# A change to a kernel

A Trainium2 kernel in Tile for eight cores. Each change is traced through the code before it is run; then its result is given, and at the end why.

## The reference

~~~python
import numpy as np
import jax
import jax.numpy as jnp
def _softmax(x, axis=-1):
    return jax.nn.softmax(x, axis=axis)
def _gelu(x):
    return jax.nn.gelu(x, approximate=True)
def _silu(x):
    return jax.nn.silu(x)
def _sigmoid(x):
    return jax.nn.sigmoid(x)
def _layernorm(x, axis=-1, eps=1e-05):
    m = jnp.mean(x, axis=axis, keepdims=True)
    v = jnp.var(x, axis=axis, keepdims=True)
    return (x - m) / jnp.sqrt(v + eps)
def _scatter_add(tgt, idx, src, axis=0):
    return tgt.at[idx].add(src)
def _segment_sum(src, seg, n):
    return jax.ops.segment_sum(src, seg, n)
kernel_name = 'mk_flamingo_gated_d1_seqx_r4_3b7e6b'
def setup_float32(seed: int=0):
    np.random.seed(seed)
    _w = jnp.asarray
    def _rec_inputs():
        import jax
        import jax.numpy as jnp
        _rk = jax.random.key(0)
        x = 7.22e-05 + 1 * jax.random.normal(jax.random.fold_in(_rk, 1), (32, 112, 256), jnp.float32)
        _lenS = 112 - jax.random.randint(jax.random.fold_in(_rk, 7), (32,), 0, max(1, 112 // 4) + 1, jnp.int32)
        _lenS2 = 375 - jax.random.randint(jax.random.fold_in(_rk, 8), (32,), 0, max(1, 375 // 4) + 1, jnp.int32)
        _ctx_1024P = jax.random.normal(jax.random.fold_in(_rk, 11), (32, 16, 256), jnp.float32)
        _ctx_1024c = jax.random.dirichlet(jax.random.fold_in(_rk, 511), 0.3 * jnp.ones((16,), jnp.float32), (32, 375))
        _ctx_1024t = jnp.einsum('bsk,bkd->bsd', _ctx_1024c, _ctx_1024P)
        _ctx_1024t = _ctx_1024t * jax.lax.rsqrt(jnp.mean(jnp.square(_ctx_1024t)) + 1e-12) * 0.953939
        ctx_1024 = 4.13588e-05 + 0.999923 * (_ctx_1024t + 0.3 * jax.random.normal(jax.random.fold_in(_rk, 611), (32, 375, 256), jnp.float32))
        _g = jax.random.normal(jax.random.fold_in(_rk, 9001), (2, 1), jnp.float32)
        _g = jnp.sign(_g) * jnp.maximum(jnp.abs(_g), 1.0) + (_g == 0) * 1.0
        g_xattn = _g[0]
        g_ffn = _g[1]
        return (x, ctx_1024, g_xattn, g_ffn)
    x, ctx_1024, g_xattn, g_ffn = _rec_inputs()
    def _L0_xattn_setup():
        import jax, jax.numpy as jnp
        import numpy as np
        EMB = 256
        HEADS = 16
        HEAD_DIM = EMB // HEADS
        key = jax.random.key(0)
        ks = jax.random.split(key, 11)
        B, S = (4, 512)
        scale = 1.0 / np.sqrt(EMB)
        inp = {'query': jax.random.normal(ks[0], (B, S, EMB), jnp.float32), 'key': jax.random.normal(ks[1], (B, S, EMB), jnp.float32), 'value': jax.random.normal(ks[2], (B, S, EMB), jnp.float32), 'Wq': jax.random.normal(ks[3], (EMB, EMB), jnp.float32) * scale, 'bq': jnp.zeros((EMB,), jnp.float32), 'Wk': jax.random.normal(ks[4], (EMB, EMB), jnp.float32) * scale, 'bk': jnp.zeros((EMB,), jnp.float32), 'Wv': jax.random.normal(ks[5], (EMB, EMB), jnp.float32) * scale, 'bv': jnp.zeros((EMB,), jnp.float32), 'Wo': jax.random.normal(ks[6], (EMB, EMB), jnp.float32) * scale, 'bo': jnp.zeros((EMB,), jnp.float32)}
        return inp
    _L0_xattn_all = _L0_xattn_setup()
    _L0_xattn_in = {k: v for k, v in _L0_xattn_all.items() if k in ('Wq', 'bq', 'Wk', 'bk', 'Wv', 'bv', 'Wo', 'bo')}
    del _L0_xattn_all
    def _L0_ffn_setup():
        import jax, jax.numpy as jnp
        import numpy as np
        B, S, D = (4, 512, 256)
        E, K = (8, 2)
        H = 352
        key = jax.random.key(0)
        kx, kr, k1, k2, k3 = jax.random.split(key, 5)
        s = 0.02
        return {'x': jax.random.normal(kx, (B, S, D), dtype=jnp.float32), 'w_router': jax.random.normal(kr, (E, D), dtype=jnp.float32) * s, 'w1': jax.random.normal(k1, (E, D, H), dtype=jnp.float32) * s, 'w2': jax.random.normal(k2, (E, H, D), dtype=jnp.float32) * s, 'w3': jax.random.normal(k3, (E, D, H), dtype=jnp.float32) * s}
    _L0_ffn_all = _L0_ffn_setup()
    _L0_ffn_in = {k: v for k, v in _L0_ffn_all.items() if k in ('w_router', 'w1', 'w2', 'w3')}
    del _L0_ffn_all
    return {'x': x, 'ctx_1024': ctx_1024, 'g_xattn': g_xattn, 'g_ffn': g_ffn, 'L0_xattn_Wq': _L0_xattn_in['Wq'], 'L0_xattn_bq': _L0_xattn_in['bq'], 'L0_xattn_Wk': _L0_xattn_in['Wk'], 'L0_xattn_bk': _L0_xattn_in['bk'], 'L0_xattn_Wv': _L0_xattn_in['Wv'], 'L0_xattn_bv': _L0_xattn_in['bv'], 'L0_xattn_Wo': _L0_xattn_in['Wo'], 'L0_xattn_bo': _L0_xattn_in['bo'], 'L0_ffn_w_router': _L0_ffn_in['w_router'], 'L0_ffn_w1': _L0_ffn_in['w1'], 'L0_ffn_w2': _L0_ffn_in['w2'], 'L0_ffn_w3': _L0_ffn_in['w3']}
def reference_float32(x, ctx_1024, g_xattn, g_ffn, L0_xattn_Wq, L0_xattn_bq, L0_xattn_Wk, L0_xattn_bk, L0_xattn_Wv, L0_xattn_bv, L0_xattn_Wo, L0_xattn_bo, L0_ffn_w_router, L0_ffn_w1, L0_ffn_w2, L0_ffn_w3):
    import jax
    import jax.numpy as jnp
    def _L0_xattn_ref(query, key, value, Wq, bq, Wk, bk, Wv, bv, Wo, bo):
        import jax, jax.numpy as jnp
        import numpy as np
        EMB = 256
        HEADS = 16
        HEAD_DIM = EMB // HEADS
        B, S, E = query.shape
        H, D = (HEADS, HEAD_DIM)
        def split_heads(x):
            return x.reshape(B, -1, H, D).transpose(0, 2, 1, 3)
        Q = split_heads(query @ Wq + bq)
        K = split_heads(key @ Wk + bk)
        V = split_heads(value @ Wv + bv)
        scores = jnp.einsum('bhqd,bhkd->bhqk', Q, K) / jnp.sqrt(jnp.float32(D))
        attn = jax.nn.softmax(scores, axis=-1)
        out = jnp.einsum('bhqk,bhkd->bhqd', attn, V)
        out = out.transpose(0, 2, 1, 3).reshape(B, S, E)
        return out @ Wo + bo
    def _L0_ffn_ref(x, w_router, w1, w2, w3):
        import jax, jax.numpy as jnp
        import numpy as np
        B, S, D = (4, 512, 256)
        E, K = (8, 2)
        H = 352
        bsz, seqlen, dim = x.shape
        xf = x.reshape(-1, dim)
        scores = jax.nn.softmax(xf @ w_router.T, axis=-1)
        expert_weights, expert_indices = jax.lax.top_k(scores, K)
        h = jax.nn.silu(jnp.einsum('td,edh->eth', xf, w1)) * jnp.einsum('td,edh->eth', xf, w3)
        y = jnp.einsum('eth,ehd->etd', h, w2)
        y_t = jnp.swapaxes(y, 0, 1)
        sel = jnp.take_along_axis(y_t, expert_indices[:, :, None], axis=1)
        out = jnp.sum(expert_weights[:, :, None] * sel, axis=1)
        return out.reshape(bsz, seqlen, dim)
    x = x + jnp.tanh(g_xattn[0]) * _L0_xattn_ref(_layernorm(x, axis=-1), ctx_1024, ctx_1024, L0_xattn_Wq, L0_xattn_bq, L0_xattn_Wk, L0_xattn_bk, L0_xattn_Wv, L0_xattn_bv, L0_xattn_Wo, L0_xattn_bo)
    x = x + jnp.tanh(g_ffn[0]) * _L0_ffn_ref(_layernorm(x, axis=-1), L0_ffn_w_router, L0_ffn_w1, L0_ffn_w2, L0_ffn_w3)
    return x
_drawn_inputs = setup_float32
def setup_float32(seed=0):
    import zlib
    import numpy as np
    out = dict(_drawn_inputs(seed))
    spreads = {'L0_xattn_bq': (0.0, 0.488),
     'L0_xattn_bk': (0.0, 0.8),
     'L0_xattn_bv': (0.0, 0.1),
     'L0_xattn_bo': (0.0, 0.1)}
    factors = {'L0_ffn_w_router': 8.0, 'L0_ffn_w1': 8.0, 'L0_ffn_w2': 8.0, 'L0_ffn_w3': 8.0}
    for name, (base, spread) in spreads.items():
        noise = np.random.default_rng([zlib.crc32(name.encode()), seed]).standard_normal(out[name].shape)
        drawn = base * np.exp(spread * noise) if base else spread * noise
        out[name] = jnp.asarray(drawn.astype(out[name].dtype))
    for name, factor in factors.items():
        out[name] = (out[name] * factor).astype(out[name].dtype)
    return out
def setup_inputs():
    return {k: jnp.asarray(v).astype(jnp.bfloat16) for k, v in setup_float32(0).items()}
def reference(**inputs):
    out = reference_float32(**{k: v.astype(jnp.float32) for k, v in inputs.items()})
    return jax.tree.map(lambda v: v.astype(jnp.bfloat16), out)
~~~

## The kernel

This version passes the check below.

~~~python
from concourse import bass, mybir
F32 = mybir.dt.float32
BF = mybir.dt.bfloat16
F16 = mybir.dt.float16
I32 = mybir.dt.int32
AF = mybir.ActivationFunctionType
OP = mybir.AluOpType
ET = mybir.EngineType
NB, T, D, KT, KP = 4, 112, 256, 3, 125
E, H = 8, 352
def input_shard_spec():
    c = ("core_a", "core_b", "hbm")
    return {"x": (c, None, None), "ctx_1024": (c, None, None)}
def kernel(tc, ins, outs):
    nc = tc.nc
    x, ctx, out = ins["x"], ins["ctx_1024"], outs[0]
    p = "L0_xattn_"
    with (
        tc.sbuf_pool(name="const", bufs=1) as cst,
        tc.sbuf_pool(name="big", bufs=1) as big,
        tc.sbuf_pool(name="work", bufs=2) as wk,
        tc.sbuf_pool(name="small", bufs=4) as sw,
        tc.psum_pool(name="psS", bufs=2) as psS,
        tc.psum_pool(name="psO", bufs=1) as psO,
        tc.psum_pool(name="psM", bufs=3) as psM,
        tc.manual_schedule(engines={ET.PE, ET.Activation, ET.DVE, ET.Pool, ET.SP}),
    ):
        x_sb = [big.tile([T, D], BF, name=f"x_sb{b}") for b in range(NB)]
        ctx_sb = [big.tile([KP, KT, D], BF, name=f"ctx_sb{b}") for b in range(NB)]
        W = {n: cst.tile([128, 2, D], BF, name=n) for n in ("Wk", "Wq", "Wv", "Wo")}
        rows = cst.tile([1, 4, D], BF, name="rows")
        grow = cst.tile([1, 2], BF, name="grow")
        wr_sb = cst.tile([E, D], BF, name="wr_sb")
        w1 = cst.tile([128, E, 2, H], BF, name="w1")
        w3 = cst.tile([128, E, 2, H], BF, name="w3")
        w2 = cst.tile([128, E, 3, D], BF, name="w2")
        def load_w(q, n):
            q.dma_start(out=W[n][:], in_=ins[p + n].rearrange("(k p) c -> p k c", p=128))
        def load_ctx(q, b):
            q.dma_start(out=ctx_sb[b][:], in_=ctx[b].rearrange("(p k) d -> p k d", k=KT))
        load_ctx(nc.sync, 0)
        nc.scalar.dma_start(out=x_sb[0][:], in_=x[0])
        load_w(nc.sync, "Wk")
        load_w(nc.scalar, "Wq")
        for b in range(1, NB):
            nc.sync.dma_start(out=x_sb[b][:], in_=x[b])
        load_w(nc.sync, "Wv")
        load_ctx(nc.sync, 1)
        load_w(nc.sync, "Wo")
        load_ctx(nc.sync, 2)
        load_ctx(nc.sync, 3)
        for e0 in range(0, E, 2):
            es = slice(e0, e0 + 2)
            nc.sync.dma_start(out=w1[:, es], in_=ins["L0_ffn_w1"][es].rearrange("e (k p) h -> p e k h", p=128))
            nc.sync.dma_start(out=w3[:, es], in_=ins["L0_ffn_w3"][es].rearrange("e (k p) h -> p e k h", p=128))
            if e0 % 4 == 0:
                e4 = slice(e0, e0 + 4)
                for k in range(2):
                    nc.sync.dma_start(out=w2[:, e4, k], in_=ins["L0_ffn_w2"][e4, k * 128:(k + 1) * 128].rearrange("e p c -> p e c"))
                nc.sync.dma_start(out=w2[:96, e4, 2], in_=ins["L0_ffn_w2"][e4, 256:352].rearrange("e p c -> p e c"))
        idb = cst.tile([128, 128], BF, name="idb")
        nc.gpsimd.memset(idb[:], 0.0)
        nc.gpsimd.affine_select(out=idb[:], in_=idb[:], compare_op=OP.not_equal, fill=1.0, base=0,
                                pattern=[[-1, 128]], channel_multiplier=1)
        pi = cst.tile([128, 1], I32, name="pi")
        nc.gpsimd.iota(pi[:], pattern=[[0, 1]], base=0, channel_multiplier=1)
        for i, n in enumerate(("bq", "bk")):
            nc.gpsimd.dma_start(out=rows[:, i], in_=ins[p + n].rearrange("(o c) -> o c", o=1))
        def late_small_loads():
            for i, n in enumerate(("bv", "bo")):
                nc.gpsimd.dma_start(out=rows[:, 2 + i], in_=ins[p + n].rearrange("(o c) -> o c", o=1))
            for i, n in enumerate(("g_xattn", "g_ffn")):
                nc.gpsimd.dma_start(out=grow[:, i:i + 1], in_=ins[n].rearrange("(o c) -> o c", o=1))
            nc.gpsimd.dma_start(out=wr_sb[:], in_=ins["L0_ffn_w_router"][:, :])
        onesb = cst.tile([1, 128], BF, name="onesb")
        nc.vector.memset(onesb[:], 1.0)
        onesf = cst.tile([1, T], F32, name="onesf")
        nc.vector.memset(onesf[:], 1.0)
        mhalf = cst.tile([T, NB], F32, name="mhalf")
        nc.vector.memset(mhalf[:], -0.5)
        warm = cst.tile([1, 2], F32, name="warm")
        nc.scalar.activation(warm[:], onesf[:, :2], AF.Exp)
        ctxT = big.tile([128, 2, NB, KT, 128], BF, name="ctxT")
        nc.vector.memset(ctxT[:, :, :, :, KP:], 0.0)
        idh = cst.tile([128, 128], F16, name="idh")
        nc.vector.tensor_copy(idh[:], idb[:])
        nc.vector.tensor_scalar(pi[:], pi[:], 4, 3, OP.arith_shift_right, OP.bitwise_and)
        msk = cst.tile([128, 4], F32, name="msk")
        for v in range(4):
            nc.vector.tensor_scalar(msk[:, v:v + 1], pi[:], float(v), None, OP.is_equal)
        mskq = cst.tile([128, 4], F32, name="mskq")
        nc.vector.tensor_scalar(mskq[:], msk[:], 0.25, None, OP.mult)
        kT = big.tile([128, 2, NB, KT, 128], BF, name="kT")
        V = big.tile([128, NB, KT, 16, 17], BF, name="V")
        qm = [big.tile([128, 2, 4, T], F16, name=f"qm{b}") for b in range(NB)]
        P = [[big.tile([128, 16 * T + 16], BF, name=f"P{i}{k}") for k in range(KT)] for i in range(2)]
        xb = big.tile([T, NB, D], F32, name="xb")
        x1 = big.tile([T, NB, D], F32, name="x1")
        xfT = big.tile([128, 2, NB, T], F16, name="xfT")
        gate = big.tile([T, NB, E], F32, name="gate")
        wrT = cst.tile([128, 2, E], BF, name="wrT")
        mine = big.tile([T, NB, D], BF, name="mine")
        cols = cst.tile([128, 4], F32, name="cols")
        bqm = cst.tile([128, 2, 4], F32, name="bqm")
        tg = cst.tile([128, 2], F32, name="tg")
        def ln_stats(src, n, tag):
            st = wk.tile([T, n, 6], F32, name="st" + tag)
            mv = wk.tile([T, n, 2], F32, name="mv" + tag)
            for i in range(n):
                nc.vector.bn_stats(st[:, i], src[i])
                nc.vector.bn_aggr(mv[:, i], st[:, i])
            rs = wk.tile([T, n], F32, name="rs" + tag)
            nc.gpsimd.tensor_scalar(rs[:], mv[:, :, 1], 1e-5, None, OP.add)
            nc.gpsimd.tensor_tensor(rs[:], rs[:], mhalf[:, :n], OP.pow)
            return mv, rs
        def ln_apply(dst, src, mv, rs, i):
            nc.vector.tensor_scalar(dst, src, mv[:, i, 0:1], rs[:, i:i + 1], OP.subtract, OP.mult)
        def ctx_tr(b):
            for k in range(2):
                cp = psM.tile([128, KT, 128], BF, name="m")
                for t in range(KT):
                    nc.tensor.transpose(cp[:, t, :KP], ctx_sb[b][:, t, k * 128:(k + 1) * 128], idb[:KP, :KP])
                nc.vector.tensor_copy(ctxT[:, k, b, :, :KP], cp[:, :, :KP])
        def k_proj(b, g, act=False):
            kp = psM.tile([128, KT, 128], F32, name="m")
            for k in range(2):
                nc.tensor.matmul(kp[:], lhsT=W["Wk"][:, k, g * 128:(g + 1) * 128], rhs=ctxT[:, k, b], start=k == 0, stop=k == 1)
            if act:
                nc.scalar.activation(kT[:, g, b], kp[:], AF.Identity, bias=cols[:, 2 + g:3 + g])
            else:
                nc.vector.tensor_scalar(kT[:, g, b], kp[:], cols[:, 2 + g:3 + g], None, OP.add)
        def v_proj(b, t):
            vp = psM.tile([128, 16, 16], F32, name="m")
            for k in range(2):
                nc.tensor.matmul(vp[:], lhsT=ctxT[:, k, b, t], rhs=W["Wv"][:, k], start=k == 0, stop=k == 1)
            nc.scalar.activation(V[:, b, t, :, :16], vp[:], AF.Copy)
        def scores(b, t, g):
            s = psS.tile([128, 2, 512], F32, name="s")
            for r in range(2):
                rr = slice(r * 64, r * 64 + 64)
                nc.tensor.matmul(s[:, r, :4 * T], lhsT=kT[rr, g, b, t], rhs=qm[b][rr, g], start=True, stop=True)
            nc.scalar.activation(
                P[b % 2][t][:, g * 8 * T:(g + 1) * 8 * T].rearrange("p (r c) -> p r c", r=2),
                s[:, :, :4 * T], AF.Exp)
        live = {}
        def av(b, t):
            if t == 0:
                live["o", b] = psO.tile([128, 16, 17], F32, name="o")
            o = live["o", b]
            for h in range(16):
                nc.tensor.matmul(o[:, h], lhsT=P[b % 2][t][:KP, h * T:h * T + 128], rhs=V[:KP, b, t, h],
                                 start=(t == 0 and h == 0), stop=t == KT - 1, skip_group_check=True)
            if t == KT - 1:
                rs = sw.tile([T, 16, 1], F32, name="rs")
                nc.vector.reciprocal(rs[:], o[:T, :, 16:17])
                on = wk.tile([T, 16, 16], F16, name="on")
                nc.vector.tensor_tensor(on[:], o[:T, :, :16], rs[:].broadcast_to([T, 16, 16]), OP.mult)
                live["on", b] = on
        def o_tr(b):
            onf = live["on", b][:].rearrange("p h d -> p (h d)")
            op = psM.tile([128, 2, T], F16, name="m")
            for k in range(2):
                nc.tensor.transpose(op[:, k], onf[:, k * 128:(k + 1) * 128], idh[:T, :T])
            oT = wk.tile([128, 2, T], F16, name="oT")
            nc.vector.tensor_copy(oT[:], op[:])
            live["oT", b] = oT
        def o_proj(b):
            oT = live["oT", b]
            ap = psM.tile([T, D], F32, name="m")
            for k in range(2):
                nc.tensor.matmul(ap[:], lhsT=oT[:, k], rhs=W["Wo"][:, k], start=k == 0, stop=k == 1)
            nc.vector.scalar_tensor_tensor(x1[:, b], ap[:], tg[:T, 0:1], xb[:, b], OP.mult, OP.add)
            mv, rs = ln_stats([x1[:, b]], 1, "b")
            xf = wk.tile([T, D], F16, name="xf")
            ln_apply(xf[:], x1[:, b], mv, rs, 0)
            live["xf", b] = xf
        def xf_tr(b):
            xf = live["xf", b]
            fp = psM.tile([128, 2, T], F16, name="m")
            for k in range(2):
                nc.tensor.transpose(fp[:, k], xf[:, k * 128:(k + 1) * 128], idh[:T, :T])
            nc.vector.tensor_copy(xfT[:, :, b], fp[:])
        def router(b):
            lp = psM.tile([T, E], F32, name="m")
            for k in range(2):
                nc.tensor.matmul(lp[:], lhsT=xfT[:, k, b], rhs=wrT[:, k], start=k == 0, stop=k == 1)
            l = sw.tile([T, E], F32, name="l")
            nc.vector.tensor_copy(l[:], lp[:])
            m8 = sw.tile([T, 8], F32, name="m8")
            nc.vector.max(m8[:], l[:])
            nm = sw.tile([T, 1], F32, name="nm")
            nc.vector.tensor_single_scalar(nm[:], m8[:, 0:1], -1.0, OP.mult)
            ex = sw.tile([T, E], F32, name="ex")
            sm = sw.tile([T, 1], F32, name="sm")
            nc.scalar.activation(ex[:], l[:], AF.Exp, bias=nm[:], accum_out=sm[:])
            live["r", b] = l, m8, ex, sm
        def gates(b):
            l, m8, ex, sm = live["r", b]
            nc.vector.reciprocal(sm[:], sm[:])
            nc.vector.tensor_tensor(sm[:], sm[:], tg[:T, 1:2], OP.mult)
            nc.vector.scalar_tensor_tensor(ex[:], l[:], m8[:, 1:2], ex[:], OP.is_ge, OP.mult)
            nc.vector.tensor_scalar(gate[:, b], ex[:], sm[:], None, OP.mult)
        cp = psO.tile([128, 4], F32, name="o")
        for i in range(4):
            nc.tensor.matmul(cp[:, i:i + 1], lhsT=rows[:, i // 2, (i % 2) * 128:(i % 2 + 1) * 128], rhs=onesb[:, :1],
                             start=i == 0, stop=True, skip_group_check=True)
        mv0, rs0 = ln_stats([x_sb[0][:]], 1, "a")
        late_small_loads()
        ctx_tr(0)
        xn0 = wk.tile([T, D], F16, name="xn0")
        ln_apply(xn0[:], x_sb[0][:], mv0, rs0, 0)
        xp = psM.tile([128, 2, T], F16, name="m")
        for k in range(2):
            nc.tensor.transpose(xp[:, k], xn0[:, k * 128:(k + 1) * 128], idh[:T, :T])
        xnT0 = wk.tile([128, 2, T], F16, name="xnT0")
        nc.vector.tensor_copy(cols[:], cp[:])
        nc.vector.tensor_copy(xnT0[:], xp[:])
        for g in range(2):
            nc.vector.tensor_scalar(bqm[:, g], mskq[:], cols[:, g:g + 1], None, OP.mult)
        def q0(g):
            qp = psM.tile([128, T], F32, name="m")
            for k in range(2):
                nc.tensor.matmul(qp[:], lhsT=W["Wq"][:, k, g * 128:(g + 1) * 128], rhs=xnT0[:, k], start=k == 0, stop=k == 1)
            for v in range(4):
                if v < 2:
                    nc.scalar.activation(qm[0][:, g, v], qp[:], AF.Identity, scale=mskq[:, v:v + 1], bias=bqm[:, g, v:v + 1])
                else:
                    nc.vector.tensor_scalar(qm[0][:, g, v], qp[:], mskq[:, v:v + 1], bqm[:, g, v:v + 1], OP.mult, OP.add)
        k_proj(0, 0, act=True)
        q0(0)
        k_proj(0, 1, act=True)
        q0(1)
        def early(j):
            if j == 0:
                for i in range(2):
                    for k in range(KT):
                        nc.gpsimd.memset(P[i][k][:, 16 * T:], 0.0)
                nc.gpsimd.memset(V[:, :, :, :, 16:17], 1.0)
                live["ln"] = ln_stats([x_sb[b][:] for b in range(1, NB)], 3, "c")
                xn = big.tile([T, 3, D], F16, name="xn")
                mv, rs = live["ln"]
                for i in range(3):
                    ln_apply(xn[:, i], x_sb[i + 1][:], mv, rs, i)
                live["xn"] = xn
            elif j == 1:
                xnT = big.tile([128, 2, 3, T], F16, name="xnT")
                for k in range(2):
                    xp = psM.tile([128, 3, T], F16, name="m")
                    for i in range(3):
                        nc.tensor.transpose(xp[:, i], live["xn"][:, i, k * 128:(k + 1) * 128], idh[:T, :T])
                    nc.vector.tensor_copy(xnT[:, k], xp[:])
                live["xnT"] = xnT
            elif j in (2, 3):
                g = j - 2
                qp = psM.tile([128, 3, T], F32, name="m")
                for k in range(2):
                    nc.tensor.matmul(qp[:], lhsT=W["Wq"][:, k, g * 128:(g + 1) * 128], rhs=live["xnT"][:, k], start=k == 0, stop=k == 1)
                q = wk.tile([128, 3, T], F16, name="q")
                nc.vector.tensor_scalar(q[:], qp[:], cols[:, g:g + 1], 0.25, OP.add, OP.mult)
                live["q", g] = q
                for v in range(4):
                    nc.gpsimd.tensor_scalar(qm[1][:, g, v], q[:, 0], msk[:, v:v + 1], None, OP.mult)
                if g == 1:
                    for b in range(2, NB):
                        for gg in range(2):
                            for v in range(4):
                                nc.gpsimd.tensor_scalar(qm[b][:, gg, v], live["q", gg][:, b - 1], msk[:, v:v + 1], None, OP.mult)
            elif j == 4:
                wrp = psM.tile([128, 2, E], BF, name="m")
                for k in range(2):
                    nc.tensor.transpose(wrp[:, k], wr_sb[:, k * 128:(k + 1) * 128], idb[:E, :E])
                nc.vector.tensor_copy(wrT[:], wrp[:])
                cp = psM.tile([128, 4], F32, name="m")
                nc.tensor.matmul(cp[:, :2], lhsT=onesb[:], rhs=grow[:], start=True, stop=True)
                nc.scalar.activation(tg[:], cp[:, :2], AF.Tanh)
                bvc = psM.tile([128, 2], F32, name="m")
                for k in range(2):
                    nc.tensor.matmul(bvc[:, k:k + 1], lhsT=rows[:, 2, k * 128:(k + 1) * 128], rhs=onesb[:, :1],
                                     start=k == 0, stop=True, skip_group_check=True)
                bvs = cst.tile([128, 2], BF, name="bvs")
                nc.vector.tensor_copy(bvs[:], bvc[:])
                live["bvs"] = bvs
            elif j == 5:
                bvs = live["bvs"]
                bp = psM.tile([1, D], F32, name="m")
                for k in range(2):
                    nc.tensor.matmul(bp[:], lhsT=bvs[:, k:k + 1], rhs=W["Wo"][:, k], start=k == 0, stop=k == 1)
                brow = cst.tile([1, D], F32, name="brow")
                nc.vector.tensor_tensor(brow[:], bp[:], rows[:, 3], OP.add)
                live["brow"] = brow
            elif j == 6:
                bb = psM.tile([T, D], F32, name="m")
                nc.tensor.matmul(bb[:], lhsT=onesf[:], rhs=live["brow"][:], start=True, stop=True)
                bbs = cst.tile([T, D], F32, name="bbs")
                nc.vector.tensor_scalar(bbs[:], bb[:], tg[:T, 0:1], None, OP.mult)
                for b in range(NB):
                    nc.gpsimd.tensor_tensor(xb[:, b], bbs[:], x_sb[b][:], OP.add)
        for b in range(NB):
            for j in range(6):
                scores(b, j // 2, j % 2)
                if 6 * b + j <= 6:
                    early(6 * b + j)
                if j < 3:
                    v_proj(b, j)
                if j == 0 and b > 1:
                    router(b - 2)
                if j == 1 and b > 1:
                    gates(b - 2)
                if j == 1 and b:
                    av(b - 1, 2)
                if j == 2 and b:
                    o_tr(b - 1)
                if j == 3:
                    av(b, 0)
                    if b + 1 < NB:
                        ctx_tr(b + 1)
                    if b:
                        o_proj(b - 1)
                if j in (4, 5) and b + 1 < NB:
                    k_proj(b + 1, j - 4)
                if j == 5:
                    av(b, 1)
                    if b:
                        xf_tr(b - 1)
        router(NB - 2)
        every = big.tile([T, 8, NB * D], BF, name="every")
        def hidden(e, bs):
            n = len(bs)
            fs = slice(bs[0], bs[0] + n)
            hs = wk.tile([128, 3, n, T], BF, name="hs")
            for m in range(3):
                mw = min(128, H - m * 128)
                s = psS.tile([128, 2, 512], F32, name="s")
                for i, w in enumerate((w1, w3)):
                    for k in range(2):
                        nc.tensor.matmul(s[:mw, i, :n * T], lhsT=w[:, e, k, m * 128:m * 128 + mw], rhs=xfT[:, k, fs], start=k == 0, stop=k == 1)
                sl = wk.tile([128, n * T], BF, name="sl")
                nc.scalar.activation(sl[:mw], s[:mw, 0, :n * T], AF.Silu)
                nc.vector.tensor_tensor(hs[:mw, m].rearrange("p b t -> p (b t)"), s[:mw, 1, :n * T], sl[:mw], OP.mult)
            return hs
        def project(e, bs, hs):
            for i, b in enumerate(bs):
                y = psM.tile([T, D], F32, name="m")
                for m in range(3):
                    mw = min(128, H - m * 128)
                    nc.tensor.matmul(y[:], lhsT=hs[:mw, m, i], rhs=w2[:mw, e, m], start=m == 0, stop=m == 2)
                dst = mine if e == E - 1 else x1
                nc.vector.scalar_tensor_tensor(dst[:, b], y[:], gate[:, b, e:e + 1], x1[:, b], OP.mult, OP.add)
        tail = [lambda: av(3, 2), lambda: (gates(2), o_tr(3)), lambda: o_proj(3), None, lambda: xf_tr(3),
                lambda: router(3), lambda: gates(3)]
        tail[0]()
        tail[1]()
        tail[2]()
        tail[4]()
        tail[5]()
        tail[6]()
        prev = None
        for bs in ([0, 1], [2, 3]):
            for e in range(E):
                hs = hidden(e, bs)
                if prev:
                    project(*prev)
                prev = (e, bs, hs)
        project(*prev)
        with tc.collective(replica_groups=[list(range(8))], shared_outs=[every[:]], sems=1) as cc:
            (recv,) = cc.sems
            inc = cc.remote_dma_broadcast_einops(every[:], mine[:].rearrange("p b d -> p (b d)"), remote_sem=recv, repeat="R p f -> S p R f")
            cc.wait_inc(recv, inc, acquire=[every[:]])
        nc.sync.dma_start(out=out.rearrange("(r b) t d -> t r b d", r=8), in_=every[:].rearrange("p r (b d) -> p r b d", b=NB))
~~~

## The check

Each version is built for the chip and then run in the instruction-level simulator with its race detector on. The run must end, and the outputs must be finite and agree with the reference within bounds. A version can fail by a data race, a semaphore race, a deadlock, NaN or inf, wrong values, a read of memory that it has not written, or a refusal by the build. The simulator fills memory that was never written with NaN and refuses most reads of bytes that still belong to an earlier tile. Tile gives a tile its slot at its first write; tiles of one tag take their slots in the order in which the code first writes them, while other ready work may be reordered; a deadlock over slots is found when the kernel is built. The race detector takes semaphore waits and drains, with what follows from them, as order. Queue order serves between TensorE's matmuls and transposes, except in the row-tile case below; on another engine it does not order a compute instruction's write after an earlier compute instruction's read, whatever the distance. It also counts as data races, when nothing orders them, two engines on one PSUM bank and 32-partition quadrant, reads included; two matmuls from different row tiles of one tiling mode into one bank and quadrant; and two Pool instructions in which different Q7 cores both read or both write the same 16 partitions, the cores being counted from each operand's start partition. A wait on an engine's compute instruction covers its earlier compute instructions. Most reads of SBUF or PSUM bytes last written under another tensor's name are refused, padding included.

## Change 1, to the kernel above

~~~diff
--- before.py
+++ after.py
@@ -78,6 +78,10 @@
         nc.vector.memset(onesf[:], 1.0)
         mhalf = cst.tile([T, NB], F32, name="mhalf")
         nc.vector.memset(mhalf[:], -0.5)
+        zb = cst.tile([128, 128], BF, name="zb")
+        nc.vector.memset(zb[:], 0.0)
+        ebase = cst.tile([T, E], F32, name="ebase")
+        nc.vector.memset(ebase[:], 2.718281828459045)
         warm = cst.tile([1, 2], F32, name="warm")
         nc.scalar.activation(warm[:], onesf[:, :2], AF.Exp)
         ctxT = big.tile([128, 2, NB, KT, 128], BF, name="ctxT")
@@ -115,12 +119,15 @@
             return mv, rs
         def ln_apply(dst, src, mv, rs, i):
             nc.vector.tensor_scalar(dst, src, mv[:, i, 0:1], rs[:, i:i + 1], OP.subtract, OP.mult)
-        def ctx_tr(b):
+        def ctx_tr(b, act=False):
             for k in range(2):
                 cp = psM.tile([128, KT, 128], BF, name="m")
                 for t in range(KT):
                     nc.tensor.transpose(cp[:, t, :KP], ctx_sb[b][:, t, k * 128:(k + 1) * 128], idb[:KP, :KP])
-                nc.vector.tensor_copy(ctxT[:, k, b, :, :KP], cp[:, :, :KP])
+                if act and k:
+                    nc.scalar.activation(ctxT[:, k, b, :, :KP], cp[:, :, :KP], AF.Copy)
+                else:
+                    nc.vector.tensor_copy(ctxT[:, k, b, :, :KP], cp[:, :, :KP])
         def k_proj(b, g, act=False):
             kp = psM.tile([128, KT, 128], F32, name="m")
             for k in range(2):
@@ -170,7 +177,9 @@
             for k in range(2):
                 nc.tensor.matmul(ap[:], lhsT=oT[:, k], rhs=W["Wo"][:, k], start=k == 0, stop=k == 1)
             nc.vector.scalar_tensor_tensor(x1[:, b], ap[:], tg[:T, 0:1], xb[:, b], OP.mult, OP.add)
-            mv, rs = ln_stats([x1[:, b]], 1, "b")
+            live["ln", b] = ln_stats([x1[:, b]], 1, "b")
+        def xf_apply(b):
+            mv, rs = live["ln", b]
             xf = wk.tile([T, D], F16, name="xf")
             ln_apply(xf[:], x1[:, b], mv, rs, 0)
             live["xf", b] = xf
@@ -188,32 +197,38 @@
             nc.vector.tensor_copy(l[:], lp[:])
             m8 = sw.tile([T, 8], F32, name="m8")
             nc.vector.max(m8[:], l[:])
-            nm = sw.tile([T, 1], F32, name="nm")
-            nc.vector.tensor_single_scalar(nm[:], m8[:, 0:1], -1.0, OP.mult)
             ex = sw.tile([T, E], F32, name="ex")
+            nc.vector.tensor_scalar(ex[:], l[:], m8[:, 0:1], None, OP.subtract)
+            nc.gpsimd.tensor_tensor(ex[:], ebase[:], ex[:], OP.pow)
+            live["r", b] = l, m8, ex
+        def gates(b):
+            l, m8, ex = live["r", b]
             sm = sw.tile([T, 1], F32, name="sm")
-            nc.scalar.activation(ex[:], l[:], AF.Exp, bias=nm[:], accum_out=sm[:])
-            live["r", b] = l, m8, ex, sm
-        def gates(b):
-            l, m8, ex, sm = live["r", b]
+            nc.vector.reduce_sum(sm[:], ex[:], axis=mybir.AxisListType.X)
             nc.vector.reciprocal(sm[:], sm[:])
-            nc.vector.tensor_tensor(sm[:], sm[:], tg[:T, 1:2], OP.mult)
             nc.vector.scalar_tensor_tensor(ex[:], l[:], m8[:, 1:2], ex[:], OP.is_ge, OP.mult)
-            nc.vector.tensor_scalar(gate[:, b], ex[:], sm[:], None, OP.mult)
+            nc.vector.tensor_scalar(gate[:, b], ex[:], sm[:], tg[:T, 1:2], OP.mult, OP.mult)
+        wp = psS.tile([128, 2, 512], F32, name="s")
+        for i in range(24):
+            nc.tensor.matmul(wp[:, 0, :128], lhsT=zb[:], rhs=zb[:], start=True, stop=True)
         cp = psO.tile([128, 4], F32, name="o")
         for i in range(4):
             nc.tensor.matmul(cp[:, i:i + 1], lhsT=rows[:, i // 2, (i % 2) * 128:(i % 2 + 1) * 128], rhs=onesb[:, :1],
                              start=i == 0, stop=True, skip_group_check=True)
         mv0, rs0 = ln_stats([x_sb[0][:]], 1, "a")
-        late_small_loads()
-        ctx_tr(0)
+        for i in range(2):
+            for k in range(KT):
+                nc.gpsimd.memset(P[i][k][:, 16 * T:], 0.0)
+        nc.gpsimd.memset(V[:, :, :, :, 16:17], 1.0)
         xn0 = wk.tile([T, D], F16, name="xn0")
+        ctx_tr(0, act=True)
         ln_apply(xn0[:], x_sb[0][:], mv0, rs0, 0)
+        nc.vector.tensor_copy(cols[:], cp[:])
+        k_proj(0, 0, act=True)
         xp = psM.tile([128, 2, T], F16, name="m")
         for k in range(2):
             nc.tensor.transpose(xp[:, k], xn0[:, k * 128:(k + 1) * 128], idh[:T, :T])
         xnT0 = wk.tile([128, 2, T], F16, name="xnT0")
-        nc.vector.tensor_copy(cols[:], cp[:])
         nc.vector.tensor_copy(xnT0[:], xp[:])
         for g in range(2):
             nc.vector.tensor_scalar(bqm[:, g], mskq[:], cols[:, g:g + 1], None, OP.mult)
@@ -226,23 +241,32 @@
                     nc.scalar.activation(qm[0][:, g, v], qp[:], AF.Identity, scale=mskq[:, v:v + 1], bias=bqm[:, g, v:v + 1])
                 else:
                     nc.vector.tensor_scalar(qm[0][:, g, v], qp[:], mskq[:, v:v + 1], bqm[:, g, v:v + 1], OP.mult, OP.add)
-        k_proj(0, 0, act=True)
         q0(0)
         k_proj(0, 1, act=True)
         q0(1)
+        def q_rest(g):
+            qp = psM.tile([128, 3, T], F32, name="m")
+            for k in range(2):
+                nc.tensor.matmul(qp[:], lhsT=W["Wq"][:, k, g * 128:(g + 1) * 128], rhs=live["xnT"][:, k], start=k == 0, stop=k == 1)
+            q = wk.tile([128, 3, T], F16, name="q")
+            nc.vector.tensor_scalar(q[:], qp[:], cols[:, g:g + 1], 0.25, OP.add, OP.mult)
+            live["q", g] = q
+            for v in range(4):
+                nc.vector.tensor_scalar(qm[1][:, g, v], q[:, 0], msk[:, v:v + 1], None, OP.mult)
+        def q_masks(b, g):
+            for v in range(4):
+                nc.gpsimd.tensor_scalar(qm[b][:, g, v], live["q", g][:, b - 1], msk[:, v:v + 1], None, OP.mult)
         def early(j):
             if j == 0:
-                for i in range(2):
-                    for k in range(KT):
-                        nc.gpsimd.memset(P[i][k][:, 16 * T:], 0.0)
-                nc.gpsimd.memset(V[:, :, :, :, 16:17], 1.0)
+                late_small_loads()
                 live["ln"] = ln_stats([x_sb[b][:] for b in range(1, NB)], 3, "c")
+            elif j == 2:
                 xn = big.tile([T, 3, D], F16, name="xn")
                 mv, rs = live["ln"]
                 for i in range(3):
                     ln_apply(xn[:, i], x_sb[i + 1][:], mv, rs, i)
                 live["xn"] = xn
-            elif j == 1:
+            elif j == 3:
                 xnT = big.tile([128, 2, 3, T], F16, name="xnT")
                 for k in range(2):
                     xp = psM.tile([128, 3, T], F16, name="m")
@@ -250,29 +274,16 @@
                         nc.tensor.transpose(xp[:, i], live["xn"][:, i, k * 128:(k + 1) * 128], idh[:T, :T])
                     nc.vector.tensor_copy(xnT[:, k], xp[:])
                 live["xnT"] = xnT
-            elif j in (2, 3):
-                g = j - 2
-                qp = psM.tile([128, 3, T], F32, name="m")
-                for k in range(2):
-                    nc.tensor.matmul(qp[:], lhsT=W["Wq"][:, k, g * 128:(g + 1) * 128], rhs=live["xnT"][:, k], start=k == 0, stop=k == 1)
-                q = wk.tile([128, 3, T], F16, name="q")
-                nc.vector.tensor_scalar(q[:], qp[:], cols[:, g:g + 1], 0.25, OP.add, OP.mult)
-                live["q", g] = q
-                for v in range(4):
-                    nc.gpsimd.tensor_scalar(qm[1][:, g, v], q[:, 0], msk[:, v:v + 1], None, OP.mult)
-                if g == 1:
-                    for b in range(2, NB):
-                        for gg in range(2):
-                            for v in range(4):
-                                nc.gpsimd.tensor_scalar(qm[b][:, gg, v], live["q", gg][:, b - 1], msk[:, v:v + 1], None, OP.mult)
-            elif j == 4:
+            elif j in (4, 5):
+                q_rest(j - 4)
+            elif j == 6:
                 wrp = psM.tile([128, 2, E], BF, name="m")
                 for k in range(2):
                     nc.tensor.transpose(wrp[:, k], wr_sb[:, k * 128:(k + 1) * 128], idb[:E, :E])
                 nc.vector.tensor_copy(wrT[:], wrp[:])
-                cp = psM.tile([128, 4], F32, name="m")
-                nc.tensor.matmul(cp[:, :2], lhsT=onesb[:], rhs=grow[:], start=True, stop=True)
-                nc.scalar.activation(tg[:], cp[:, :2], AF.Tanh)
+                gp = psM.tile([128, 2], F32, name="m")
+                nc.tensor.matmul(gp[:], lhsT=onesb[:], rhs=grow[:], start=True, stop=True)
+                nc.scalar.activation(tg[:], gp[:], AF.Tanh)
                 bvc = psM.tile([128, 2], F32, name="m")
                 for k in range(2):
                     nc.tensor.matmul(bvc[:, k:k + 1], lhsT=rows[:, 2, k * 128:(k + 1) * 128], rhs=onesb[:, :1],
@@ -280,7 +291,7 @@
                 bvs = cst.tile([128, 2], BF, name="bvs")
                 nc.vector.tensor_copy(bvs[:], bvc[:])
                 live["bvs"] = bvs
-            elif j == 5:
+            elif j == 7:
                 bvs = live["bvs"]
                 bp = psM.tile([1, D], F32, name="m")
                 for k in range(2):
@@ -288,26 +299,31 @@
                 brow = cst.tile([1, D], F32, name="brow")
                 nc.vector.tensor_tensor(brow[:], bp[:], rows[:, 3], OP.add)
                 live["brow"] = brow
-            elif j == 6:
+            elif j == 8:
                 bb = psM.tile([T, D], F32, name="m")
                 nc.tensor.matmul(bb[:], lhsT=onesf[:], rhs=live["brow"][:], start=True, stop=True)
                 bbs = cst.tile([T, D], F32, name="bbs")
                 nc.vector.tensor_scalar(bbs[:], bb[:], tg[:T, 0:1], None, OP.mult)
-                for b in range(NB):
-                    nc.gpsimd.tensor_tensor(xb[:, b], bbs[:], x_sb[b][:], OP.add)
+                live["bbs"] = bbs
+                nc.gpsimd.tensor_tensor(xb[:, 0], bbs[:], x_sb[0][:], OP.add)
+            if j in (6, 7):
+                q_masks(2, j - 6)
+            if j in (12, 13):
+                q_masks(3, j - 12)
+            if j in (10, 11, 14):
+                b = {10: 1, 11: 2, 14: 3}[j]
+                nc.gpsimd.tensor_tensor(xb[:, b], live["bbs"][:], x_sb[b][:], OP.add)
         for b in range(NB):
             for j in range(6):
                 scores(b, j // 2, j % 2)
-                if 6 * b + j <= 6:
-                    early(6 * b + j)
                 if j < 3:
                     v_proj(b, j)
                 if j == 0 and b > 1:
-                    router(b - 2)
-                if j == 1 and b > 1:
-                    gates(b - 2)
+                    xf_apply(b - 2)
                 if j == 1 and b:
                     av(b - 1, 2)
+                if j == 2 and b > 1:
+                    xf_tr(b - 2)
                 if j == 2 and b:
                     o_tr(b - 1)
                 if j == 3:
@@ -316,52 +332,66 @@
                         ctx_tr(b + 1)
                     if b:
                         o_proj(b - 1)
+                    if b > 1:
+                        router(b - 2)
                 if j in (4, 5) and b + 1 < NB:
                     k_proj(b + 1, j - 4)
                 if j == 5:
                     av(b, 1)
-                    if b:
-                        xf_tr(b - 1)
-        router(NB - 2)
+                    if b > 1:
+                        gates(b - 2)
+                early(6 * b + j)
         every = big.tile([T, 8, NB * D], BF, name="every")
-        def hidden(e, bs):
-            n = len(bs)
-            fs = slice(bs[0], bs[0] + n)
-            hs = wk.tile([128, 3, n, T], BF, name="hs")
-            for m in range(3):
-                mw = min(128, H - m * 128)
-                s = psS.tile([128, 2, 512], F32, name="s")
-                for i, w in enumerate((w1, w3)):
+        def pair(parts, bs):
+            n = len(bs) * T
+            fs = slice(bs[0], bs[0] + len(bs))
+            mw = parts[0][2]
+            s = psS.tile([128, 2, 512], F32, name="s")
+            for i, (e, m, mw) in enumerate(parts):
+                for w, c in ((w1, 0), (w3, n)):
                     for k in range(2):
-                        nc.tensor.matmul(s[:mw, i, :n * T], lhsT=w[:, e, k, m * 128:m * 128 + mw], rhs=xfT[:, k, fs], start=k == 0, stop=k == 1)
-                sl = wk.tile([128, n * T], BF, name="sl")
-                nc.scalar.activation(sl[:mw], s[:mw, 0, :n * T], AF.Silu)
-                nc.vector.tensor_tensor(hs[:mw, m].rearrange("p b t -> p (b t)"), s[:mw, 1, :n * T], sl[:mw], OP.mult)
+                        nc.tensor.matmul(s[:mw, i, c:c + n], lhsT=w[:, e, k, m * 128:m * 128 + mw], rhs=xfT[:, k, fs],
+                                         start=k == 0 and c == 0, stop=k == 1, skip_group_check=True)
+            sl = sw.tile([128, 2, n], BF, name="sl")
+            nc.scalar.activation(sl[:mw], s[:mw, :, :n], AF.Silu)
+            hs = sw.tile([128, 2, n], BF, name="hs" if mw == 128 else "hr")
+            nc.vector.tensor_tensor(hs[:mw], s[:mw, :, n:2 * n], sl[:mw], OP.mult)
             return hs
-        def project(e, bs, hs):
+        def project(e, bs, chunks):
+            y = psM.tile([T, 2, D], F32, name="m")
             for i, b in enumerate(bs):
-                y = psM.tile([T, D], F32, name="m")
                 for m in range(3):
                     mw = min(128, H - m * 128)
-                    nc.tensor.matmul(y[:], lhsT=hs[:mw, m, i], rhs=w2[:mw, e, m], start=m == 0, stop=m == 2)
+                    nc.tensor.matmul(y[:, i], lhsT=chunks[m][:mw, i * T:(i + 1) * T], rhs=w2[:mw, e, m],
+                                     start=m == 0 and i == 0, stop=m == 2, skip_group_check=True)
+            for i, b in enumerate(bs):
                 dst = mine if e == E - 1 else x1
-                nc.vector.scalar_tensor_tensor(dst[:, b], y[:], gate[:, b, e:e + 1], x1[:, b], OP.mult, OP.add)
-        tail = [lambda: av(3, 2), lambda: (gates(2), o_tr(3)), lambda: o_proj(3), None, lambda: xf_tr(3),
-                lambda: router(3), lambda: gates(3)]
+                nc.vector.scalar_tensor_tensor(dst[:, b], y[:, i], gate[:, b, e:e + 1], x1[:, b], OP.mult, OP.add)
+        tail = [lambda: av(3, 2), lambda: xf_apply(2), lambda: o_tr(3), lambda: xf_tr(2), lambda: o_proj(3), lambda: router(2), None,
+                lambda: gates(2), lambda: xf_apply(3), lambda: xf_tr(3), lambda: router(3), None, lambda: gates(3)]
+        jobs = []
+        for bs in ([0, 1], [2, 3]):
+            for e in range(0, E, 2):
+                jobs.append(("pair", [(e, 0, 128), (e, 1, 128)], bs))
+                jobs.append(("pair", [(e, 2, 96), (e + 1, 2, 96)], bs))
+                jobs.append(("pair", [(e + 1, 0, 128), (e + 1, 1, 128)], bs))
         tail[0]()
-        tail[1]()
-        tail[2]()
-        tail[4]()
-        tail[5]()
-        tail[6]()
-        prev = None
-        for bs in ([0, 1], [2, 3]):
-            for e in range(E):
-                hs = hidden(e, bs)
-                if prev:
-                    project(*prev)
-                prev = (e, bs, hs)
-        project(*prev)
+        hold = []
+        def flush(i):
+            parts, bs, h = hold[i]
+            (e, m, _), full = parts[0], hold[i - 1]
+            if m == 2:
+                project(e, bs, [full[2][:, 0], full[2][:, 1], h[:, 0]])
+            elif e % 2:
+                project(e, bs, [h[:, 0], h[:, 1], full[2][:, 1]])
+        for i, (_, parts, bs) in enumerate(jobs):
+            h = pair(parts, bs)
+            hold.append((parts, bs, h))
+            if 1 + i < len(tail) and tail[1 + i]:
+                tail[1 + i]()
+            if i:
+                flush(i - 1)
+        flush(len(jobs) - 1)
         with tc.collective(replica_groups=[list(range(8))], shared_outs=[every[:]], sems=1) as cc:
             (recv,) = cc.sems
             inc = cc.remote_dma_broadcast_einops(every[:], mine[:].rearrange("p b d -> p (b d)"), remote_sem=recv, repeat="R p f -> S p R f")
~~~

### Trace

1. Hunks in order.
 - `zb`, `ebase`: new `cst` tiles, memset on DVE.
 - `ctx_tr(b, act)`: the k=1 copy may go to ACT.
 - `o_proj` stores its statistics in `live["ln", b]`; the new `xf_apply` makes `xf`.
 - `router` and `gates`: Exp with `accum_out` becomes subtract, Pool `pow` with `ebase`, and `reduce_sum`; `nm` is gone.
 - `wp`: 24 matmuls into a psS tile. The pad memsets of P and V come earlier, `late_small_loads` later, and `cols` and `k_proj(0, 0)` are reordered.
 - `q_rest`, `q_masks`, `early`: masks split over DVE and Pool, stages renumbered up to 14, and called last in each trip.
 - Loop: `xf_apply`, `xf_tr`, `router`, `gates` lag by two batches.
 - `pair` and `project`: two chunks per psS tile, `y` as `[T, 2, D]`, new tags in `sw`; `tail` interleaved with 24 jobs.

2. Warm-up. `zb` is memset before PE reads it. `wp[:, 0, :128]` takes one psS slot of two banks. Each matmul has `start=True`, all are on the same row tile, and the Trainium skill's PSUM page says matmuls complete in program order. Nothing reads `wp`, so its slot is free after the 24th. The second or third `s` tile waits only on that.

3. Prologue order. Is `cols` written before `k_proj(0, 0, act=True)` reads it as bias? `nc.vector.tensor_copy(cols[:], cp[:])` precedes that call, and `cp` is filled by four matmuls from `rows[:, 0..1]`. The two halves of `ctxT` are copied by DVE (k=0) and ACT (k=1); columns 125..127 come from the earlier memset. An ACT read of bf16 PSUM is legal, and the destination is SBUF. psM slots: cp, cp, kp, then `xp` takes the first cp's slot, whose DVE copy is already issued. DVE meets `ln_apply` before `cols`; it waits on Pool's `rs`, which was issued before the memsets. No circle.

4. P and V pads. The P tails are columns 1792..1807, while `scores` writes 0..1791. The last head of `av` reads 1680..1807, all written. V column 16 is memset; `v_proj` fills 0..15. Both precede trip 0, so moving `early` behind `v_proj` loses nothing.

5. Are the delayed early stages ready for their readers? With n = 6b+j:
 - Loads at n=0; statistics at 0, `xn` at 2, `xnT` at 3.
 - `q_rest` at 4 and 5 fills `qm[1]`; `scores(1, 0, 0)` is at n=6.
 - `q_masks(2, 0/1)` at 6 and 7, first read at 12. `q_masks(3, 0/1)` at 12 and 13, first read at 18.
 - `tg` and `wrT` at 6, `brow` at 7, `bbs` and `xb[:, 0]` at 8; `o_proj(0)` is at n=9.
 - `xb` 1, 2, 3 at 10, 11, 14; `o_proj(1)` at 15, `o_proj(2)` at 21, `o_proj(3)` in the tail.
 Every writer comes first. Tag `q` has two bufs and exactly two tiles, so keeping them to n=13 blocks nobody. The key `live["ln"]` differs from `live["ln", b]`.

6. Lagging LN. `stb/mvb/rsb` have two bufs: b=0 at n=9, b=1 at 15, with `xf_apply(0)` at 12 between them. b=2 at 21 reuses b=0's slot, already read. b=3 is in `tail[4]`, after `xf_apply(1)` at 18 and `xf_apply(2)` in `tail[1]`. `xf` goes to `xf_tr` at most two trips later, at most two alive. `router(b-2)` at j=3 follows `xf_tr(b-2)` at j=2.

7. Router arithmetic. `ex = l - max` is at most 0, and `pow(e, ex)` lies in (0, 1]; the maximum gives 1, so the sum is at least 1 and its reciprocal is finite. Pool operands are SBUF F32 from partition 0, with the output in place element by element. In `gates`, does the masking of `ex` race with `reduce_sum`'s read of it? `reciprocal(sm, sm)` needs the sum, so a wait on `reduce_sum` stands before the masked write. The two pointer scalars `sm` and `tg[:T, 1:2]` are both F32, so they have the same dtype, as the Trainium skill's vector page demands. The product equals the former gate.

8. `pair` accumulation. n=224: w1 goes to columns 0..223 of bank i, w3 to 224..447. `start=k == 0 and c == 0` clears the bank once, over three quadrants for mw=96 and four for 128. By the Trainium skill's PSUM page, w3's first matmul finds its columns' bits clear and overwrites; its k=1 adds. The next i is another bank. ACT reads `s[:mw, :, :224]`, and DVE's product needs `sl`, so it comes after ACT on those banks. DVE has one PSUM input. Rows 96..127 of `hr` are never read.

9. `project`. `y` is 2×256×4 = 2048 bytes, exactly one bank. Only i=0, m=0 starts; y[:, 1] begins on clear bits. Could the add on y[:, 0] meet PE still writing y[:, 1]? Both adds follow all six matmuls in the code, and same-bank accesses by two engines within a tensor are serialized by the bank-level tracker. PSUM total: 4 + 1 + 3 = 8 banks.

10. Job indices. There are 24 jobs. i=0: (0, m0/m1); i=1: `hr` for experts 0 and 1; i=2: expert 1. `flush(0)` has m=0 and e=0 and does nothing, its `hold[-1]` being harmless. `flush(1)` projects e=0 with `full` = job 0. `flush(2)` projects e=1 with `full[2][:, 1]` from job 1. A middle trip, `flush(13)`: e=0 on batches [2, 3]. The last, `flush(23)`: e=7, writing `mine`. Every expert runs once per batch pair. Tiles die within about two jobs, and four bufs cover them.

11. Tail against jobs. Jobs 0..11 read `xfT` batches 0 and 1, transposed at n=14 and n=20; their gates are written at n=17 and n=23. Jobs from 12 need batches 2 and 3: `xf_tr(2)` runs after job 2, `xf_tr(3)` after job 8, `gates(2)` after job 6 and `gates(3)` after job 11. The first project on [2, 3] is after job 14. `o_proj(3)` writes `x1[:, 3]` after job 3, before `xf_apply(3)` after job 7. `av(3, 2)` precedes `o_tr(3)`. The collective still follows all of `mine`.

12. Weighing. Growth in SBUF is about 7 KiB against a sum well below 200 KiB. The riskiest access is w3's `start=False` first matmul sharing a bank with w1; the single clear at `k == 0 and c == 0` closes it. The bank sharing in `y` rests on bank-level tracking. No fault is found, so a pass is forecast.

Verdict before the run: it passes the check (chance of passing: 87 in 100).

### Result

The version passed the check.

## Why change 1 passed

A near version gave wrong values:

~~~text
AssertionError: relative error 2.416439e-01 > 2e-2
assert 0.24164394613541146 < 0.02
~~~

From that version to this one:

~~~diff
--- before.py
+++ after.py
@@ -378,4 +378,11 @@
         tail[0]()
         hold = []
+        def flush(i):
+            parts, bs, h = hold[i]
+            (e, m, _), full = parts[0], hold[i - 1]
+            if m == 2:
+                project(e, bs, [full[2][:, 0], full[2][:, 1], h[:, 0]])
+            elif e % 2:
+                project(e, bs, [h[:, 0], h[:, 1], full[2][:, 1]])
         for i, (_, parts, bs) in enumerate(jobs):
             h = pair(parts, bs)
@@ -383,12 +390,7 @@
             if 1 + i < len(tail) and tail[1 + i]:
                 tail[1 + i]()
-            ready = hold[:-1] if i + 1 < len(jobs) else hold
-            if len(ready) >= 2 and ready[-1][0][0][1] == 2:
-                pa, pr = ready[-2][2], ready[-1][2]
-                e = ready[-1][0][0][0]
-                project(e, bs if False else ready[-1][1], [pa[:, 0], pa[:, 1], pr[:, 0]])
-            elif len(ready) >= 3 and ready[-1][0][0][1] == 0 and ready[-2][0][0][1] == 2:
-                pa, pr = ready[-1][2], ready[-2][2]
-                project(ready[-1][0][0][0], ready[-1][1], [pa[:, 0], pa[:, 1], pr[:, 1]])
+            if i:
+                flush(i - 1)
+        flush(len(jobs) - 1)
         with tc.collective(replica_groups=[list(range(8))], shared_outs=[every[:]], sems=1) as cc:
             (recv,) = cc.sems
~~~

The easiest place to break is the deferred projection. Each job is flushed one trip late, so jobs 22 and 23 must still be flushed at the end. Here `if i:` / `flush(i - 1)` covers jobs 0 to 22, job 22 in the trip i=23. `flush(len(jobs) - 1)` then covers job 23, so all 16 projections run.

The near version had `ready = hold[:-1] if i + 1 < len(jobs) else hold`. Up to i=22 it looked at job i-1, ending with job 21. At i=23 `ready` became the whole list, so it looked at job 23 and job 22 was never the last entry. Job 22 is the remainder pair `[(6, 2, 96), (7, 2, 96)]` on [2, 3], whose turn projects expert 6. Job 23 still projected expert 7 into `mine` from an `x1` without expert 6, so batches 2 and 3 of every core lost that expert wherever the router chose it. That yields finite, wrong values, as in "relative error 2.416439e-01 > 2e-2"; the message does not name the expert.

The deciding rule comes from the code: every job index must be visited once. The w1/w3 bank sharing holds as step 8 says: one clear per bank, then disjoint columns.

The trace in hindsight. The forecast was right. Step 10 decided it: it ran `flush(0)`, `flush(1)`, `flush(2)`, `flush(13)` and `flush(23)` and concluded "Every expert runs once per batch pair". The recount agrees: 24 jobs, 8 projections per batch pair, with `flush(22)` in the trip i=23 giving expert 6 on [2, 3]. Step 12 ranked the shared bank of w1 and w3 as riskiest, while the near version broke in the job loop; step 10 had traced that loop, though it did not run `flush(22)`, the index that the near version lost. The passing run settles, for the simulator, the bank sharing in `y` of step 9, which rested on the bank-level tracker, and the `pow` values of step 7. How either behaves on a chip is not run.

To carry over. When a software-pipelined loop handles item i-1 in trip i and drains at the end, list the indices handled in the last two trips and after the loop, checking that each index is handled exactly once.
